# A change to a kernel

A Trainium2 kernel in raw Bass. Each change is traced through the code before it is run; then its result is given, and at the end why.

## The inputs

From the reference program:

~~~python
kernel_name = 'mk_xattn_ffn_d1_seqx_r8_f7d9f7'
~~~

The reference program's inputs, by name, type and shape:

~~~text
x: float32 [4, 256, 256]
ctx_1024: float32 [4, 256, 128]
L0_xattn_in_proj_w: float32 [256, 128]
L0_xattn_conv_w: float32 [256, 4]
L0_xattn_conv_b: float32 [256]
L0_xattn_x_proj_w: float32 [40, 256]
L0_xattn_dt_proj_w: float32 [256, 8]
L0_xattn_dt_proj_b: float32 [256]
L0_xattn_A_log: float32 [256, 16]
L0_xattn_D: float32 [256]
L0_ffn_gate_w: float32 [256, 8]
L0_ffn_w1: float32 [8, 256, 128]
L0_ffn_b1: float32 [8, 128]
L0_ffn_w2: float32 [8, 128, 256]
L0_ffn_b2: float32 [8, 256]
L0_ffn_shared_w1: float32 [256, 256]
L0_ffn_shared_b1: float32 [256]
L0_ffn_shared_w2: float32 [256, 256]
L0_ffn_shared_b2: float32 [256]
~~~

## The kernel

This version passes the check below. Parts that the changes do not touch are left out, as marked.

~~~python
import math
from contextlib import ExitStack
import concourse.bass as bass
from concourse import mybir
F32 = mybir.dt.float32
F32R = mybir.dt.float32r
BF16 = mybir.dt.bfloat16
U32 = mybir.dt.uint32
ALU = mybir.AluOpType
ACT = mybir.ActivationFunctionType
P = 128
LN_EPS = 1e-5
def mamba_xattn_moe_ffn(
    nc: bass.Bass,
    x_in: bass.AP,
    ctx_in: bass.AP,
    in_proj_w: bass.AP,
    conv_w: bass.AP,
    conv_b: bass.AP,
    x_proj_w: bass.AP,
    dt_proj_w: bass.AP,
    dt_proj_b: bass.AP,
# ... lines 23 to 34 left out
):
    B, L, DI = x_in.shape
    DM = ctx_in.shape[2]
    DC = conv_w.shape[1]
    DR = dt_proj_w.shape[1]
    DS = A_log.shape[1]
    NE, D, H = w1.shape
    CH = DI // P
    LT = L // P
    T = B * LT
    PAIRS = B // 2
    BP = B // PAIRS
    W = BP * L
    TP = T // PAIRS
    UNITS = DS * CH
    SUMS = (DS, DS - 2)
    SH = shared_w1.shape[1]
    HC = NE + SH // P
    PAD = DC - 1
    LP = L + PAD + 1
    assert DM == P and D == DI and H == P and W == 512 and CH == 2 and LT == 2
    BC = 2 * DS
    assert BC == 32
    XR = 3 * BC + DR
    with ExitStack() as ctx:
        def sb(name, shape, dt=F32):
            return ctx.enter_context(nc.sbuf_tensor(name, shape, dt))
        def sem(name):
            return ctx.enter_context(nc.semaphore(name))
        NA, NC, ND, NH, NP = 4, 3, 3, 3, 5
        NHID = 4
# ... lines 66 to 80 left out
        xp_nat = sb("xp_nat", [DR + BC, DI])
        xpT = sb("xpT", [P, CH, XR])
        dt_nat = sb("dt_nat", [P, CH, P])
        dtT = sb("dtT", [P, CH, P])
        skip = dt_nat
        ident = sb("ident", [P, P])
        selector = sb("selector", [3 * BC, BC], BF16)
        u = sb("u", [P, PAIRS, CH, W])
        sz = sb("sz", [P, PAIRS, CH, W])
        minus_half = sb("minus_half", [P, T])
        zstat = sb("zstat", [P, T, 6])
        zmv = sb("zmv", [P, T, 2])
        zrstd = sb("zrstd", [P, T])
# ... lines 94 to 112 left out
        xf = ctx_nat[:].rearrange("p (t r) d -> p t (r d)", r=2)
        xfT = sb("xfT", [P, 2, CH, T * P], F32R)
# ... lines 115 to 131 left out
        hc = w_up[:].rearrange("p c j h -> p (c j h)")[:, 0:NP * W].rearrange("p (s w) -> p s w", w=W)
# ... lines 133 to 138 left out
        bank = [ctx.enter_context(nc.psum_tensor(f"bank{i}", [P, 512], F32)) for i in range(8)]
# ... lines 140 to 174 left out
        h_xfT = sem("h_xfT")
        s_hidh = sem("s_hidh")
# ... lines 177 to 185 left out
        s_u = sem("s_u")
# ... lines 187 to 202 left out
        s_delta = sem("s_delta")
# ... lines 204 to 212 left out
        s_hc = sem("s_hc")
        s_y = sem("s_y")
        s_yf = sem("s_yf")
        s_tail = sem("s_tail")
        s_yT = sem("s_yT")
        s_x2 = sem("s_x2")
        s_nst = sem("s_nst")
        s_nmv = sem("s_nmv")
        s_nr = sem("s_nr")
        s_xf = sem("s_xf")
        s_xfT = sem("s_xfT")
        s_xfTe = sem("s_xfTe")
        s_lg = sem("s_lg")
        s_lgT = sem("s_lgT")
        s_lgTe = sem("s_lgTe")
        s_lge = sem("s_lge")
        s_mx = sem("s_mx")
        s_mi = sem("s_mi")
# ... lines 231 to 236 left out
        k_skip = sem("k_skip")
        s_nmr = sem("s_nmr")
        s_up = sem("s_up")
# ... lines 240 to 246 left out
        def as_rows(v):
            return v.rearrange("(c p) -> c p", p=P)
        def chans(v):
            return v.rearrange("(c p) k -> p c k", p=P)
        def batches(ap):
            return ap.rearrange("p (b l) -> p b l", b=BP)
        def conv_out(q, c):
            return p_sum[0][c] if q == 0 else (bank[4], p_m)[c]
        def ctx_out(q):
            return (p_b[0], p_c[1])[q]
        def dt_out(q, c):
            return p_b[c] if q == 0 else (bank[4], p_m)[c]
        def misc(q, g):
            return ((bank[5], bank[6]), (bank[4], bank[7]))[q][g]
        def groups_with(m):
            q, j = divmod(m, HC)
            return q * (NE + 1) + min(j, NE) + 1
        w_blocks = [(w_up[:, c, j:j + 5], w_ups[:, 0, c, j:j + 5], w_ups[:, 1, c, j:j + 5]) for j in (0, 5) for c in range(CH)]
        w_blocks += [(w_dn[:, j:j + 2], w_dns[:, 0, j:j + 2], w_dns[:, 1, j:j + 2]) for j in range(0, HC, 2)]
        UPS = 2 * CH
        def weights_low(engine, queue, k):
            raw, high, low = w_blocks[k]
            queue.wait_ge(h_up if k < UPS else h_dn, k + 1 if k < UPS else k + 1 - UPS)
            engine.tensor_tensor(low, raw, high.bitcast(F32), ALU.subtract).then_inc(e_up if k < UPS else e_dn, 1)
        last_n = hst[:, (PAIRS * DS - 1) % NH]
        assert (PAIRS * DS - 2) * CH % NP + CH <= NP
        def drive_factor(engine, queue, q, c):
            queue.wait_ge(s_delta, q * CH + c + 1)
            engine.tensor_tensor(du[:, q, c, :], delta[:, q, c, :], u[:, q, c, :], ALU.mult).then_inc(s_du, 1)
        block = ctx.enter_context(nc.Block())
        @block.sync
        def _(sp_):
            def load(dst, src, done):
                sp_.dma_start(dst, src).then_inc(done, 16)
            def load_ctx(q):
                load(ctx_nat[:, q * TP:(q + 1) * TP, :], ctx_tok[:, q * TP:(q + 1) * TP, :], l_ctx[q])
# ... lines 283 to 308 left out
        def _(pool):
# ... lines 310 to 316 left out
            for r in range(3):
                nc.gpsimd.affine_select(out=selector[:], in_=selector[:], compare_op=ALU.not_equal, fill=1.0,
                                        base=-BC * r, pattern=[[-1, BC]], channel_multiplier=1).then_inc(k_sel, 1)
                pool.wait_ge(k_sel, r + 1)
            nc.gpsimd.memset(minus_half[:], -0.5).then_inc(k_const, 1)
            nc.gpsimd.iota(experts[:], [[1, NE]], base=0, channel_multiplier=0,
                           allow_small_or_imprecise_dtypes=True).then_inc(k_const, 1)
            nc.gpsimd.memset(gates[:, :, NE:NE + 1], 1.0).then_inc(k_const, 1)
            for slot in decay:
                nc.gpsimd.memset(slot.rearrange("p c (b l) -> p (c b) l", b=BP)[:, :, 0:1], 0.0).then_inc(k_const, 1)
            nc.gpsimd.memset(e_base[:], math.e).then_inc(k_const, 1)
            pool.wait_ge(k_const, 2)
            def rstd(o, var, steps, done):
                nc.gpsimd.tensor_scalar(o, var, LN_EPS, None, ALU.add).then_inc(k_pool, 1)
                pool.wait_ge(k_pool, steps)
                nc.gpsimd.tensor_tensor(o, o, minus_half[:, 0:var.shape[1]], ALU.pow).then_inc(done, 1)
            for q in range(PAIRS):
                pool.wait_ge(s_zmv, (q + 1) * TP)
                rstd(zrstd[:, q * TP:(q + 1) * TP], zmv[:, q * TP:(q + 1) * TP, 1], 3 + q, s_zr)
            pool.wait_ge(s_aneg, 1)
            nc.gpsimd.tensor_scalar(aneg[:], aneg[:], -1.0, None, ALU.mult).then_inc(s_aneg, 1)
            for k in range(UPS):
                weights_low(nc.gpsimd, pool, k)
            pool.wait_ge(e_up, UPS)
            def gate_exp(q):
                pool.wait_ge(s_gd, q + 1)
                pool.wait_ge(k_const, 5 + NA)
                a, b = q * TP, (q + 1) * TP
                nc.gpsimd.tensor_tensor(ge[:, a:b], e_base[:], gd[:, a:b], ALU.pow).then_inc(s_ge, 1)
            def token_rstd(q):
                a, b = q * TP, (q + 1) * TP
                pool.wait_ge(s_nmv, b)
                rstd(nrstd[:, a:b], nmv[:, a:b, 1], 3 + PAIRS + q, s_nr)
            for q in range(PAIRS):
                for n in range(DS):
                    if q == 0 and n == 12:
                        drive_factor(nc.gpsimd, pool, 1, 0)
                    if q == 1 and n == 5:
                        token_rstd(0)
                    k = q * DS + n
                    if k == PAIRS * DS - 1:
                        break
                    for c in range(CH):
                        i = k * CH + c
                        if i == 0:
                            pool.wait_ge(s_first, 1)
                        else:
                            pool.wait_ge(s_h, k + 1)
                        pool.wait_ge(s_cbc, k + 1)
                        if i >= NP:
                            pool.wait_ge(s_y, i - NP + 1)
                        nc.gpsimd.tensor_tensor(hc[:, i % NP, :], hst[:, k % NH, c, :], c_bc[:, k % NC, :], ALU.mult).then_inc(s_hc, 1)
            gate_exp(0)
            for m in range(PAIRS * HC):
                if m == 5:
                    token_rstd(1)
                if m == HC + 1:
                    gate_exp(1)
                pool.wait_ge(s_hid32, m + 1)
                if m >= NHID:
                    pool.wait_ge(s_dn, 2 * groups_with(m - NHID))
                nc.gpsimd.tensor_tensor(hid_low[:, m % NHID, :], hid32[:, m % 2, :], hid_high[:, m % NHID, :].bitcast(F32),
                                        ALU.subtract).then_inc(s_hid, 1)
        @block.scalar
        def _(act):
# ... lines 382 to 385 left out
            act.wait_ge(t_ctx, 1)
            nc.scalar.copy(ctxT[:, 0, 0:BP, PAD:PAD + L], batches(ctx_out(0)[:])).then_inc(h_ctx, 1)
            for c in range(CH):
                act.wait_ge(t_taps, c + 1)
                nc.scalar.copy(w_tapsT[:, 0, c], p_sum[0][c][:].rearrange("p (k d) -> p k d", k=DC)).then_inc(h_taps, 1)
            def silu_u(q, c):
                act.wait_ge(s_xc, q * CH + c + 1)
                act.wait_ge(e_cols, 1)
                nc.scalar.activation(u[:, q, c, :], conv_out(q, c)[:], ACT.Silu, bias=cb[:, c:c + 1]).then_inc(s_u, 1)
            def silu_z(t):
                q = t // TP
                b, c = divmod(t - q * TP, LT)
                nc.scalar.activation(sz[:, q, c, b * L:(b + 1) * L], x[:, t, :], ACT.Silu, scale=zrstd[:, t:t + 1],
                                     bias=znmr[:, t:t + 1]).then_inc(s_sz, 1)
            def dt_rows(q):
                act.wait_ge(s_xd, q + 1)
                if q:
                    act.wait_ge(s_v, q * CH)
                nc.scalar.copy(xdt[3 * BC:XR, :], p_m[3 * BC:XR, :]).then_inc(s_xdt, 1)
            def softplus_abs(q, c):
                act.wait_ge(s_v, q * CH + c + 1)
                if q:
                    act.wait_ge(s_delta, c + 1)
                nc.scalar.activation(sp[:, c, :], dt_out(q, c)[:], ACT.Abs, bias=dtb[:, c:c + 1]).then_inc(s_abs, 1)
            def bc_high(q):
                nc.scalar.copy(bc3[:, q, :], p_m[0:3 * BC, :]).then_inc(s_hi, 1)
            def bc_middle(q):
                act.wait_ge(s_rest, q + 1)
                nc.scalar.copy(bc3[0:2 * BC, q, :], bc_rest[:]).then_inc(s_mid, 1)
            def positive(q, c):
                act.wait_ge(s_v, q * CH + c + 1)
                act.wait_ge(s_delta, c + 1)
                nc.scalar.activation(vpos[:, c, :], dt_out(q, c)[:], ACT.Relu, bias=dtb[:, c:c + 1]).then_inc(s_vpos, 1)
            def norm_scale(q):
                a = q * TP
                act.wait_ge(s_nmr, 1)
                for t in range(TP):
                    nc.scalar.activation(xf[:, t, :], x[:, a + t, :], ACT.Identity, scale=nrstd[:, a + t:a + t + 1],
                                         bias=nnmr[:, t:t + 1]).then_inc(s_xf, 1)
            def logits_out(q):
                act.wait_ge(s_lgT, q + 1)
                if q:
                    act.wait_ge(s_lg, q)
                nc.scalar.copy(lgT, misc(q, 1)[0:NE, :]).then_inc(s_lgTe, 1)
            def gatesT_out(q):
                act.wait_ge(s_gT, q + 1)
                act.wait_ge(s_tail, 2)
                nc.scalar.copy(gatesT[:, q * W:(q + 1) * W], misc(1, q)[0:NE + 1, :]).then_inc(s_gTe, 1)
            def softplus_exp(q, c):
                act.wait_ge(s_abs, q * CH + c + 1)
                nc.scalar.activation(sp[:, c, :], sp[:, c, :], ACT.Exp, scale=-1.0).then_inc(s_ex, 1)
            def softplus_log(q, c):
                act.wait_ge(s_ex, q * CH + c + 1)
                nc.scalar.activation(sp[:, c, :], sp[:, c, :], ACT.Ln, bias=1.0).then_inc(s_ln, 1)
            def weights_high(k):
                raw, high, low = w_blocks[k]
                act.wait_ge(l_dn, 32)
                nc.scalar.copy(high, raw).then_inc(h_dn, 1)
            def spread_C(q, n):
                k = q * DS + n
                act.wait_ge(s_C, k + 1)
                if k >= NC:
                    act.wait_ge(s_hc, (k - NC + 1) * CH)
                nc.scalar.copy(c_bc[:, k % NC, :], p_c[k % 2][:]).then_inc(s_cbc, 1)
            def xfT_out(q, c):
                act.wait_ge(s_xfT, q * CH + c + 1)
                nc.scalar.copy(xfT[:, 0, c, q * W:(q + 1) * W], misc(q, c)[:]).then_inc(h_xfT, 1)
            silu_u(0, 0)
            silu_u(0, 1)
            act.wait_ge(s_z, 1)
            for t in range(TP):
# ... lines 457 to 471 left out
            for q in range(PAIRS):
                for n in range(DS):
                    for c in range(CH):
                        k = q * DS + n
                        if n == 0:
                            act.wait_ge(s_delta, q * CH + c + 1)
                        if k >= NA:
                            act.wait_ge(s_h, k - NA + 1)
# ... lines 480 to 500 left out
                    if q == 1 and n in (1, 2, 3, 4, 5):
                        weights_high(UPS + n - 1)
                    if q == 1 and n == 9:
                        norm_scale(0)
                    if q == 1 and n in (12, 13):
                        xfT_out(0, n - 12)
            logits_out(0)
            nc.scalar.preload_act_table_set("silu_and_others")
            act.wait_ge(s_h, PAIRS * DS - NA + 1)
            for t in range(TP, T):
                silu_z(t)
            nc.scalar.preload_act_table_set("gelu_and_others")
            act.wait_ge(s_delta, PAIRS * CH)
            for q in range(PAIRS):
                for j in range(HC):
                    m = q * HC + j
                    act.wait_ge(s_up, m + 1)
                    if m >= NHID:
                        act.wait_ge(s_dn, 2 * groups_with(m - NHID))
                    nc.scalar.activation(hid_high[:, m % NHID, :], p_up[m % 3][:], ACT.Gelu, bias=b1T[:, j:j + 1]).then_inc(s_hidh, 1)
                    if m >= 2:
                        act.wait_ge(s_hid, m - 1)
                    nc.scalar.activation(hid32[:, m % 2, :], p_up[m % 3][:], ACT.Gelu, bias=b1T[:, j:j + 1]).then_inc(s_hid32, 1)
                    if q == 0 and j in (6, 7):
                        xfT_out(1, j - 6)
                    if (q, j) == (0, 9):
                        logits_out(1)
                    if (q, j) in ((0, 4), (1, 3)):
                        gatesT_out(q)
        @block.vector
        def _(dve):
            nc.vector.memset(dt_nat[:], 0.0).then_inc(k_zero, 1)
            dve.wait_ge(l_win, 32)
            for c in range(CH):
                for k in range(DC):
                    nc.vector.tensor_scalar(w_taps[:, c, k, :], w_in[:, c, :], cw[:, c, k:k + 1], None, ALU.mult).then_inc(s_taps, 1)
            def ctx_low(q):
                dve.wait_ge(h_ctx, q + 1)
                ours = slice(q * BP, (q + 1) * BP)
                nc.vector.tensor_tensor(ctxT[:, 1, ours, PAD:PAD + L], batches(ctx_out(q)[:]),
                                        ctxT[:, 0, ours, PAD:PAD + L].bitcast(F32), ALU.subtract).then_inc(e_ctx, 1)
            ctx_low(0)
            for c in range(CH):
                dve.wait_ge(h_taps, c + 1)
                nc.vector.tensor_tensor(w_tapsT[:, 1, c], p_sum[0][c][:].rearrange("p (k d) -> p k d", k=DC),
                                        w_tapsT[:, 0, c].bitcast(F32), ALU.subtract).then_inc(e_taps, 1)
            dve.wait_ge(t_xp, 1)
            xpt = p_c[0][:, 0:CH * (DR + BC)].rearrange("p (c r) -> p c r", c=CH)
# ... lines 549 to 554 left out
            def norm_z(q):
                a, b = q * TP, (q + 1) * TP
                dve.wait_ge(l_x[q], 16)
                for t in range(a, b):
                    nc.vector.bn_stats(zstat[:, t, :], x[:, t, :]).then_inc(s_zst, 1)
                for t in range(a, b):
                    dve.wait_ge(s_zst, t + 1)
                    nc.vector.bn_aggr(zmv[:, t, :], zstat[:, t, :]).then_inc(s_zmv, 1)
            def norm_z_offset(q):
                a, b = q * TP, (q + 1) * TP
                dve.wait_ge(s_zr, q + 1)
                nc.vector.scalar_tensor_tensor(znmr[:, a:b], zmv[:, a:b, 0], -1.0, zrstd[:, a:b], ALU.mult,
                                               ALU.mult).then_inc(s_z, 1)
            def bc_rests(q):
                dve.wait_ge(s_hi, q + 1)
                if q:
                    dve.wait_ge(s_bc3, q)
                nc.vector.tensor_tensor(bc_rest[:], p_m[0:2 * BC, :], bc3[0:2 * BC, q, :], ALU.subtract).then_inc(s_rest, 1)
            def bc_low(q):
                dve.wait_ge(s_mid, q + 1)
                third = bc3[BC:2 * BC, q, :]
                nc.vector.tensor_tensor(third, bc_rest[BC:2 * BC, :], third, ALU.subtract).then_inc(s_bc3, 1)
            def positive(q, c):
                dve.wait_ge(s_abs, q * CH + c + 1)
                nc.vector.tensor_scalar(vpos[:, c, :], dt_out(q, c)[:], dtb[:, c:c + 1], 0.0, ALU.add, ALU.max).then_inc(s_vpos, 1)
            def softplus_end(q, c):
                dve.wait_ge(s_ln, q * CH + c + 1)
                dve.wait_ge(s_vpos, q * CH + c + 1)
                nc.vector.tensor_tensor(delta[:, q, c, :], vpos[:, c, :], sp[:, c, :], ALU.add).then_inc(s_delta, 1)
            def drive(k):
                q, n = divmod(k, DS)
                if n == 0:
                    dve.wait_ge(s_du, (q + 1) * CH)
                dve.wait_ge(s_B, k + 1)
                if k >= ND:
                    dve.wait_ge(s_h, k - ND + 1)
                nc.vector.tensor_tensor(dbu[:, k % ND], du[:, q], p_b[n % 2][:].unsqueeze(1).to_broadcast([P, CH, W]),
                                        ALU.mult).then_inc(s_dbu, 1)
            def scan(k):
                dve.wait_ge(s_dbu, k + 1)
                dve.wait_ge(s_decay, (k + 1) * CH)
                if k >= NH:
                    dve.wait_ge(s_hc, (k - NH + 1) * CH)
                nc.vector.tensor_tensor_scan(*(slot.rearrange("p c w -> p (c w)") for slot in (
                    hst[:, k % NH], decay[k % NA], dbu[:, k % ND])), 0.0, ALU.mult, ALU.add).then_inc(s_h, 1)
            def drive_first(c):
                dve.wait_ge(s_du, c + 1)
                dve.wait_ge(s_B, 1)
                nc.vector.tensor_tensor(dbu[:, 0, c], du[:, 0, c], p_b[0][:], ALU.mult).then_inc((s_drive1, s_dbu)[c], 1)
            def scan_first(c):
                dve.wait_ge((s_drive1, s_dbu)[c], 1)
                dve.wait_ge(s_decay, c + 1)
                nc.vector.tensor_tensor_scan(hst[:, 0, c], decay[0][:, c], dbu[:, 0, c], 0.0, ALU.mult,
                                             ALU.add).then_inc((s_first, s_h)[c], 1)
            def finish_y(q):
                dve.wait_ge(s_y, sum(SUMS[:q + 1]) * CH)
                dve.wait_ge(s_sz, (q + 1) * TP)
                if q:
                    dve.wait_ge(s_yT, q * TP)
                for c in range(CH):
                    if q:
                        dve.wait_ge(s_tail, 2)
                        nc.vector.tensor_tensor(yt[:, c, :], p_sum[q][c][:], last_n[:, c, :], ALU.add).then_inc(s_tail, 1)
                        dve.wait_ge(s_tail, 3 + c)
                    nc.vector.tensor_tensor(yt[:, c, :], yt[:, c, :] if q else p_sum[q][c][:], sz[:, q, c, :],
                                            ALU.mult).then_inc(s_yf, 1)
            def last_product():
                n_last = PAIRS * DS - 1
                dve.wait_ge(s_cbc, n_last + 1)
                dve.wait_ge(s_h, n_last + 1)
                nc.vector.tensor_tensor(last_n, last_n, c_bc[:, n_last % NC, :].unsqueeze(1).to_broadcast([P, CH, W]),
                                        ALU.mult).then_inc(s_tail, 1)
            def last_sum():
                i = (PAIRS * DS - 2) * CH
                dve.wait_ge(s_hc, i + CH)
                dve.wait_ge(s_tail, 1)
                nc.vector.tensor_tensor(last_n, last_n, hc[:, i % NP:i % NP + CH, :], ALU.add).then_inc(s_tail, 1)
            def residual(q, g):
                t = q * TP + 2 * g
                dve.wait_ge(s_yT, t + 2)
                nc.vector.tensor_tensor(x[:, t:t + 2, :], x[:, t:t + 2, :], misc(q, g)[:].rearrange("p (t d) -> p t d", t=2),
                                        ALU.add).then_inc(s_x2, 1)
            def norm(q):
                a, b = q * TP, (q + 1) * TP
                dve.wait_ge(s_x2, b // 2)
                for t in range(a, b):
                    nc.vector.bn_stats(nstat[:, t, :], x[:, t, :]).then_inc(s_nst, 1)
                for t in range(a, b):
                    dve.wait_ge(s_nst, t + 1)
                    nc.vector.bn_aggr(nmv[:, t, :], nstat[:, t, :]).then_inc(s_nmv, 1)
            def norm_offset(q):
                a, b = q * TP, (q + 1) * TP
                dve.wait_ge(s_nr, q + 1)
                nc.vector.scalar_tensor_tensor(nnmr[:], nmv[:, a:b, 0], -1.0, nrstd[:, a:b], ALU.mult,
                                               ALU.mult).then_inc(s_nmr, 1)
            def norm_scale(q):
                a, b = q * TP, (q + 1) * TP
                dve.wait_ge(s_nr, q + 1)
                for t in range(a, b):
                    nc.vector.tensor_scalar(xf[:, t - a, :], x[:, t, :], nmv[:, t, 0:1], nrstd[:, t:t + 1], ALU.subtract,
                                            ALU.mult).then_inc(s_xf, 1)
            def xfT_low(q, c):
                dve.wait_ge(h_xfT, q * CH + c + 1)
                ours = slice(q * W, (q + 1) * W)
                nc.vector.tensor_tensor(xfT[:, 1, c, ours], misc(q, c)[:], xfT[:, 0, c, ours].bitcast(F32),
                                        ALU.subtract).then_inc(s_xfTe, 1)
            def top2(q):
                a, b = q * TP, (q + 1) * TP
                dve.wait_ge(s_lg, q + 1)
                nc.vector.tensor_copy(lg[:, a:b, :], misc(q, 1)[:, 0:TP * NE].rearrange("p (t e) -> p t e", t=TP)).then_inc(s_lge, 1)
                dve.wait_ge(s_lge, q + 1)
                for t in range(a, b):
                    nc.vector.max(mx[:, t, :], lg[:, t, :]).then_inc(s_mx, 1)
                for t in range(a, b):
                    dve.wait_ge(s_mx, t + 1)
                    nc.vector.max_index(mi[:, t, :], mx[:, t, :], lg[:, t, :]).then_inc(s_mi, 1)
                nc.vector.tensor_tensor(gd[:, a:b], mx[:, a:b, 1], mx[:, a:b, 0], ALU.subtract).then_inc(s_gd, 1)
                dve.wait_ge(s_mi, b)
                nc.vector.tensor_copy(mif[:, a:b, :], mi[:, a:b, 0:2]).then_inc(s_g, 1)
            def gate(q):
                a, b = q * TP, (q + 1) * TP
                g = 8 * q
                dve.wait_ge(s_ge, q + 1)
                nc.vector.tensor_scalar(gs[:, a:b], ge[:, a:b], 1.0, None, ALU.add).then_inc(s_g, 1)
                dve.wait_ge(s_g, g + 2)
                nc.vector.reciprocal(g12[:, a:b, 0], gs[:, a:b]).then_inc(s_g, 1)
                dve.wait_ge(s_g, g + 3)
                nc.vector.tensor_tensor(g12[:, a:b, 1], ge[:, a:b], g12[:, a:b, 0], ALU.mult).then_inc(s_g, 1)
                dve.wait_ge(k_const, 4)
                for r in range(2):
                    nc.vector.tensor_tensor(hot[:, a:b, r, :], experts[:].unsqueeze(1).to_broadcast([P, TP, NE]),
                                            mif[:, a:b, r:r + 1].to_broadcast([P, TP, NE]), ALU.is_equal).then_inc(s_g, 1)
                    dve.wait_ge(s_g, g + 5 + r)
                for r in range(2):
                    nc.vector.tensor_tensor(hot[:, a:b, r, :], hot[:, a:b, r, :],
                                            g12[:, a:b, r:r + 1].to_broadcast([P, TP, NE]), ALU.mult).then_inc(s_g, 1)
                dve.wait_ge(s_g, g + 8)
                nc.vector.tensor_tensor(gates[:, a:b, 0:NE], hot[:, a:b, 0, :], hot[:, a:b, 1, :], ALU.add).then_inc(s_gates, 1)
            norm_z(0)
            dve.wait_ge(e_cols, 1)
            for c in range(CH):
                nc.vector.tensor_scalar(skip[:, c], ident[:], dsk[:, c:c + 1], None, ALU.mult).then_inc(k_skip, 1)
            norm_z_offset(0)
            dve.wait_ge(l_gw, 16)
            nc.vector.tensor_copy(gws[:, 0], gw[:]).then_inc(h_gw, 1)
            dve.wait_ge(h_gw, 1)
            nc.vector.tensor_tensor(gws[:, 1], gw[:], gws[:, 0].bitcast(F32), ALU.subtract).then_inc(e_gw, 1)
            dve.wait_ge(t_ctx, 2)
            nc.vector.tensor_copy(ctxT[:, 0, BP:B, PAD:PAD + L], batches(ctx_out(1)[:])).then_inc(h_ctx, 1)
# ... lines 704 to 722 left out
            for q in range(PAIRS):
                for n in range(DS):
# ... lines 725 to 731 left out
                    if q == 0:
                        if n == 7:
                            bc_rests(1)
                        if n == 13:
                            bc_low(1)
                        if n in (10, 12):
                            softplus_end(1, n // 2 - 5)
                        if n == 14:
                            drive_factor(nc.vector, dve, 1, 1)
                    if q == 1:
                        if n == 2:
                            finish_y(0)
                        if n == 3:
                            residual(0, 0)
                            residual(0, 1)
                        if n == 4:
                            norm(0)
                        if n == 6:
                            norm_offset(0)
                        if n in (12, 13):
                            xfT_low(0, n - 12)
            last_product()
            weights_low(nc.vector, dve, UPS)
            top2(0)
            last_sum()
            weights_low(nc.vector, dve, UPS + 1)
            finish_y(1)
            gate(0)
            for q in range(PAIRS):
                dve.wait_ge(s_gates, q + 1)
                for j in range(NE + 1):
                    if q == 0 and j in (0, 4, 5):
                        weights_low(nc.vector, dve, UPS + 2 + max(j - 3, 0))
                    for t in range(TP):
                        m = (q * (NE + 1) + j) * 2 + t // 2
                        dve.wait_ge(s_dn, m + 1)
                        tile = q * TP + t
                        done = (q * (NE + 1) + j) * TP + t
                        if j:
                            dve.wait_ge(s_acc, done - TP + 1)
                        po = p_o[m % 3][:, (t % 2) * D:(t % 2 + 1) * D]
                        if j < NE:
                            nc.vector.scalar_tensor_tensor(x[:, tile, :], po, gates[:, tile, j:j + 1], x[:, tile, :],
                                                           ALU.mult, ALU.add).then_inc(s_acc, 1)
                        else:
                            nc.vector.tensor_tensor(x[:, tile, :], x[:, tile, :], po, ALU.add).then_inc(s_acc, 1)
                    if q == 0:
                        if j == 1:
                            residual(1, 0)
                            residual(1, 1)
                        if j == 2:
                            norm(1)
                        if j == 3:
                            norm_scale(1)
                        if j in (5, 6):
                            xfT_low(1, j - 5)
                        if j == 7:
                            top2(1)
                        if j == NE:
                            gate(1)
        @block.tensor
        def _(pe):
            def transpose(o, i):
                n = i.shape[0]
                return nc.tensor.transpose(o, i, ident[0:n, 0:n])
            def split_matmul(o, left, right, start=True, stop=True):
                nc.tensor.matmul(o, left[0], right[0], start=start, stop=False)
                nc.tensor.matmul(o, left[0], right[1], start=False, stop=False)
                return nc.tensor.matmul(o, left[1], right[0], start=False, stop=stop)
            def transpose_ctx(q):
                pe.wait_ge(l_ctx[q], 16)
                for t in range(TP):
                    last = transpose(ctx_out(q)[:, t * P:(t + 1) * P], ctx_nat[:, q * TP + t, :])
                last.then_inc(t_ctx, 1)
            pe.wait_ge(k_ident, 1)
            for _ in range(6):
                last = nc.tensor.matmul(p_m[:, 0:P], ident[:], ident[:], start=True, stop=True)
            last.then_inc(k_warm, 1)
            transpose_ctx(0)
            for c in range(CH):
                for k in range(DC):
                    pe.wait_ge(s_taps, c * DC + k + 1)
                    last = transpose(p_sum[0][c][:, k * P:(k + 1) * P], w_taps[:, c, k, :])
                last.then_inc(t_taps, 1)
            pe.wait_ge(l_xp, 16)
            for c in range(CH):
                last = transpose(p_c[0][:, c * (DR + BC):(c + 1) * (DR + BC)], xp_nat[:, c * P:(c + 1) * P])
            last.then_inc(t_xp, 1)
            pe.wait_ge(l_dt, 16)
            pe.wait_ge(l_vec, 80)
# ... lines 822 to 825 left out
            def convolve(q, c):
                pe.wait_ge(e_ctx, q + 1)
                pe.wait_ge(e_taps, c + 1)
                if q == 1 and c == 1:
                    pe.wait_ge(s_rest, 1)
                    pe.wait_ge(s_xdt, 1)
                ours = slice(q * BP, (q + 1) * BP)
                for k in range(DC):
                    last = split_matmul(conv_out(q, c)[:], [w_tapsT[:, r, c, k, :] for r in range(2)],
                                        [ctxT[:, r, ours, k:k + L] for r in range(2)], start=(k == 0), stop=(k == DC - 1))
                last.then_inc(s_xc, 1)
            def project(q):
                pe.wait_ge(s_u, (q + 1) * CH)
                if q == 0:
                    pe.wait_ge(e_xp, 4)
                    pe.wait_ge(e_cols, 1)
                for c in range(CH):
                    last = nc.tensor.matmul(p_m[0:XR, :], xpT[:, c, :], u[:, q, c, :], start=(c == 0), stop=(c == CH - 1))
                last.then_inc(s_xd, 1)
            def dt_project(q, c):
                pe.wait_ge(s_xdt, q + 1)
                if q == 1 and c == 1:
                    pe.wait_ge(s_rest, q + 1)
                nc.tensor.matmul(dt_out(q, c)[:], dtT[3 * BC:XR, c, :], xdt[3 * BC:XR, :], start=True,
                                 stop=True).then_inc(s_v, 1)
            def spread(k):
                q, n = divmod(k, DS)
                if n == 0:
                    pe.wait_ge(s_bc3, q + 1)
                    pe.wait_ge(k_sel, 3)
                if k < 2:
                    pe.wait_ge(s_vpos, k + 1)
                else:
                    pe.wait_ge(s_dbu, k - 1)
                nc.tensor.matmul(p_b[n % 2][:], selector[:, n:n + 1].to_broadcast([3 * BC, P]), bc3[:, q, :], start=True,
                                 stop=True).then_inc(s_B, 1)
                if k >= 2:
                    pe.wait_ge(s_cbc, k - 1)
                elif k == 0:
                    pe.wait_ge(e_xp, 4)
                else:
                    pe.wait_ge(e_ctx, 2)
                nc.tensor.matmul(p_c[k % 2][:], selector[:, DS + n:DS + n + 1].to_broadcast([3 * BC, P]), bc3[:, q, :],
                                 start=True, stop=True).then_inc(s_C, 1)
            def start_sum(q):
                pe.wait_ge(k_skip, CH)
                for c in range(CH):
                    if q:
                        pe.wait_ge(s_abs, q * CH + c + 1)
                    nc.tensor.matmul(p_sum[q][c][:], skip[:, c], u[:, q, c, :], start=True, stop=False)
            def sum_n(i):
                q, n, c = i // UNITS, i % UNITS // CH, i % CH
                pe.wait_ge(s_hc, i + 1)
                nc.tensor.matmul(p_sum[q][c][:], ident[:], hc[:, i % NP, :], start=False,
                                 stop=(n == SUMS[q] - 1)).then_inc(s_y, 1)
            def transpose_y(q, g):
                pe.wait_ge(s_yf, (q + 1) * CH)
                for h in range(2):
                    for c in range(CH):
                        last = transpose(misc(q, g)[:, h * D + c * P:h * D + (c + 1) * P],
                                         yt[:, c, (2 * g + h) * P:(2 * g + h + 1) * P])
                    last.then_inc(s_yT, 1)
            def transpose_xf(q, c):
                pe.wait_ge(s_xf, (q + 1) * TP)
                for t in range(TP):
                    last = transpose(misc(q, c)[:, t * P:(t + 1) * P], xf[:, t, c * P:(c + 1) * P])
                last.then_inc(s_xfT, 1)
            def logits(q):
                pe.wait_ge(s_xfTe, (q + 1) * CH)
                pe.wait_ge(e_gw, 1)
                for c in range(CH):
                    last = split_matmul(misc(q, 1)[0:NE, :], [gws[:, r, c, :] for r in range(2)],
                                        [xfT[:, r, c, q * W:(q + 1) * W] for r in range(2)], start=(c == 0),
                                        stop=(c == CH - 1))
                last.then_inc(s_lgT, 1)
            def transpose_logits(q):
                pe.wait_ge(s_lgTe, q + 1)
                for t in range(TP):
                    last = transpose(misc(q, 1)[:, t * NE:(t + 1) * NE], lgT[:, t * P:(t + 1) * P])
                last.then_inc(s_lg, 1)
            def transpose_gates(q):
                pe.wait_ge(s_gates, q + 1)
                pe.wait_ge(*((s_lge, PAIRS) if q else (s_x2, TP // 2 + 1)))
                for t in range(TP):
                    last = transpose(misc(1, q)[0:NE + 1, t * P:(t + 1) * P], gates[:, q * TP + t, :])
                last.then_inc(s_gT, 1)
            def up(q, j):
                m = q * HC + j
                if m == 0:
                    pe.wait_ge(e_up, UPS)
                if j == 0:
                    pe.wait_ge(s_xfTe, (q + 1) * CH)
                if m >= 3:
                    pe.wait_ge(s_hid32, m - 2)
                elif m == 0:
                    pe.wait_ge(s_xfTe, CH)
                else:
                    pe.wait_ge(s_dbu, PAIRS * DS - 2 + m)
                for c in range(CH):
                    last = split_matmul(p_up[m % 3][:], [w_ups[:, r, c, j, :] for r in range(2)],
                                        [xfT[:, r, c, q * W:(q + 1) * W] for r in range(2)], start=(c == 0),
                                        stop=(c == CH - 1))
                last.then_inc(s_up, 1)
            convolve(0, 0)
            convolve(0, 1)
# ... lines 931 to 937 left out
            spread(1)
            start_sum(0)
            for k in range(PAIRS * DS + 1):
                if k + 2 < PAIRS * DS:
                    spread(k + 2)
                if k == PAIRS * DS - 1:
                    transpose_logits(0)
                if 0 <= k - PAIRS * DS + 1 < 2:
                    up(0, k - PAIRS * DS + 2)
                if 2 <= k < PAIRS * DS:
                    for c in range(CH):
                        sum_n((k - 2) * CH + c)
                q, n = divmod(k, DS)
                if q == 0:
                    if n == 4:
                        project(1)
# ... lines 954 to 957 left out
                if q == 1:
                    if n == 2:
                        transpose_y(0, 0)
                        transpose_y(0, 1)
                    if n == 9:
                        transpose_xf(0, 0)
                        transpose_xf(0, 1)
                    if n == 13:
                        logits(0)
                    if n == 14:
                        up(0, 0)
            def down(q, j):
                if q == 0 and j == 0:
                    pe.wait_ge(s_cbc, PAIRS * DS)
                if q == 0 and j == 1:
                    pe.wait_ge(s_lge, 1)
                if q == 0:
                    pe.wait_ge(e_dn, min(j // 2 + 1, HC // 2))
                chunks = [j] if j < NE else list(range(NE, HC))
                if j == NE:
                    pe.wait_ge(l_b2, 32)
                    pe.wait_ge(s_gTe, q + 1)
                banks = [(q * (NE + 1) + j) * 2 + g for g in range(2)]
                for jj in chunks:
                    pe.wait_ge(s_hid, q * HC + jj + 1)
                    for m, g in zip(banks, range(2)):
                        if m >= 3 and jj == chunks[0]:
                            pe.wait_ge(s_acc, 2 * (m - 2))
                        for h in range(2):
                            t = 2 * g + h
                            po = p_o[m % 3][:, h * D:(h + 1) * D]
                            if jj == NE:
                                nc.tensor.matmul(po, gatesT[:, (q * TP + t) * P:(q * TP + t + 1) * P], b2a[:],
                                                 start=(h == 0), stop=False)
                            slot = (q * HC + jj) % NHID
                            last = split_matmul(po, [part[:, slot, t * P:(t + 1) * P] for part in (hid_high, hid_low)],
                                                [w_dns[:, r, jj, :] for r in range(2)], start=(j < NE),
                                                stop=(j < NE or (jj == chunks[-1] and h == 1)))
                        if jj == chunks[-1]:
                            last.then_inc(s_dn, 1)
            for q in range(PAIRS):
                for j in range(NE):
# ... lines 1000 to 1002 left out
                    if q == 0:
# ... lines 1004 to 1006 left out
                        if j == 2:
                            transpose_gates(0)
                        if j == 4:
                            pe.wait_ge(s_gTe, 1)
                            transpose_xf(1, 0)
                            transpose_xf(1, 1)
                        if j == 7:
                            logits(1)
                            up(1, 0)
                            transpose_logits(1)
                            up(1, 1)
                    if q == 1 and j == 0:
                        transpose_gates(1)
                down(q, NE)
_INS = ['x', 'ctx_1024', 'L0_xattn_in_proj_w', 'L0_xattn_conv_w', 'L0_xattn_conv_b', 'L0_xattn_x_proj_w',
# ... lines 1022 to 1024 left out
_OUTS = [((4, 256, 256), 'float32')]
def kernel(**inputs):
# ... lines 1027 to 1032 left out
    for name in _INS:
        a = _np.ascontiguousarray(inputs[name])
        arrays[f"in_{name}_dram"] = a
        args.append(nc.dram_tensor(f"in_{name}_dram", a.shape, _mybir.dt.from_np(a.dtype), kind="ExternalInput").ap())
    for i, (shape, dtype) in enumerate(_OUTS):
        dt = _mybir.dt.from_np(_np.dtype(dtype))
        args.append(nc.dram_tensor(f"out_{i}_dram", shape, dt, kind="ExternalOutput").ap())
# ... lines 1040 to 1044 left out
~~~

## The check

Each version is built for the chip and then run in the instruction-level simulator with its race detector on. The run must end, and the outputs must be finite and agree with the reference within bounds. A version can fail by a data race, a semaphore race, a deadlock, NaN or inf, wrong values, a read of memory that it has not written, or a refusal by the build. The simulator fills memory that was never written with NaN and refuses most reads of bytes that still belong to an earlier tile.

## Change 1, to the kernel above

~~~diff
--- before.py
+++ after.py
@@ -47,7 +47,7 @@
     W = BP * L
     TP = T // PAIRS
     UNITS = DS * CH
-    SUMS = (DS, DS - 2)
+    SUMS = (DS, DS - 3)
     SH = shared_w1.shape[1]
     HC = NE + SH // P
     PAD = DC - 1
@@ -84,6 +84,7 @@
         dtT = sb("dtT", [P, CH, P])
         skip = dt_nat
         ident = sb("ident", [P, P])
+        minus_ident = sb("minus_ident", [P, P], F32R)
         selector = sb("selector", [3 * BC, BC], BF16)
         u = sb("u", [P, PAIRS, CH, W])
         sz = sb("sz", [P, PAIRS, CH, W])
@@ -221,6 +222,7 @@
         s_nr = sem("s_nr")
         s_xf = sem("s_xf")
         s_xfT = sem("s_xfT")
+        s_xfl = sem("s_xfl")
         s_xfTe = sem("s_xfTe")
         s_lg = sem("s_lg")
         s_lgT = sem("s_lgT")
@@ -269,7 +271,7 @@
             queue.wait_ge(h_up if k < UPS else h_dn, k + 1 if k < UPS else k + 1 - UPS)
             engine.tensor_tensor(low, raw, high.bitcast(F32), ALU.subtract).then_inc(e_up if k < UPS else e_dn, 1)
         last_n = hst[:, (PAIRS * DS - 1) % NH]
-        assert (PAIRS * DS - 2) * CH % NP + CH <= NP
+        assert (PAIRS * DS - 2) * CH % NP + CH <= NP and (PAIRS * DS - 3) * CH % NP + CH <= NP
         def drive_factor(engine, queue, q, c):
             queue.wait_ge(s_delta, q * CH + c + 1)
             engine.tensor_tensor(du[:, q, c, :], delta[:, q, c, :], u[:, q, c, :], ALU.mult).then_inc(s_du, 1)
@@ -349,8 +351,8 @@
                 rstd(nrstd[:, a:b], nmv[:, a:b, 1], 3 + PAIRS + q, s_nr)
             for q in range(PAIRS):
                 for n in range(DS):
-                    if q == 0 and n == 12:
-                        drive_factor(nc.gpsimd, pool, 1, 0)
+                    if q == 0 and n in (12, 13):
+                        drive_factor(nc.gpsimd, pool, 1, n - 12)
                     if q == 1 and n == 5:
                         token_rstd(0)
                     k = q * DS + n
@@ -366,8 +368,11 @@
                         if i >= NP:
                             pool.wait_ge(s_y, i - NP + 1)
                         nc.gpsimd.tensor_tensor(hc[:, i % NP, :], hst[:, k % NH, c, :], c_bc[:, k % NC, :], ALU.mult).then_inc(s_hc, 1)
+            weights_low(nc.gpsimd, pool, UPS)
             gate_exp(0)
             for m in range(PAIRS * HC):
+                if m in (2, 4, 6, 8):
+                    weights_low(nc.gpsimd, pool, UPS + m // 2)
                 if m == 5:
                     token_rstd(1)
                 if m == HC + 1:
@@ -447,6 +452,9 @@
                 if k >= NC:
                     act.wait_ge(s_hc, (k - NC + 1) * CH)
                 nc.scalar.copy(c_bc[:, k % NC, :], p_c[k % 2][:]).then_inc(s_cbc, 1)
+            def xfT_low(q, c):
+                act.wait_ge(s_xfl, q * CH + c + 1)
+                nc.scalar.copy(xfT[:, 1, c, q * W:(q + 1) * W], misc(q, c)[:]).then_inc(s_xfTe, 1)
             def xfT_out(q, c):
                 act.wait_ge(s_xfT, q * CH + c + 1)
                 nc.scalar.copy(xfT[:, 0, c, q * W:(q + 1) * W], misc(q, c)[:]).then_inc(h_xfT, 1)
@@ -504,13 +512,15 @@
                         norm_scale(0)
                     if q == 1 and n in (12, 13):
                         xfT_out(0, n - 12)
+                    if q == 1 and n in (14, 15):
+                        xfT_low(0, n - 14)
             logits_out(0)
             nc.scalar.preload_act_table_set("silu_and_others")
             act.wait_ge(s_h, PAIRS * DS - NA + 1)
+            act.wait_ge(s_delta, PAIRS * CH)
             for t in range(TP, T):
                 silu_z(t)
             nc.scalar.preload_act_table_set("gelu_and_others")
-            act.wait_ge(s_delta, PAIRS * CH)
             for q in range(PAIRS):
                 for j in range(HC):
                     m = q * HC + j
@@ -523,6 +533,8 @@
                     nc.scalar.activation(hid32[:, m % 2, :], p_up[m % 3][:], ACT.Gelu, bias=b1T[:, j:j + 1]).then_inc(s_hid32, 1)
                     if q == 0 and j in (6, 7):
                         xfT_out(1, j - 6)
+                    if q == 0 and j in (7, 8):
+                        xfT_low(1, j - 7)
                     if (q, j) == (0, 9):
                         logits_out(1)
                     if (q, j) in ((0, 4), (1, 3)):
@@ -613,9 +625,9 @@
                     dve.wait_ge(s_yT, q * TP)
                 for c in range(CH):
                     if q:
-                        dve.wait_ge(s_tail, 2)
+                        dve.wait_ge(s_tail, 3)
                         nc.vector.tensor_tensor(yt[:, c, :], p_sum[q][c][:], last_n[:, c, :], ALU.add).then_inc(s_tail, 1)
-                        dve.wait_ge(s_tail, 3 + c)
+                        dve.wait_ge(s_tail, 4 + c)
                     nc.vector.tensor_tensor(yt[:, c, :], yt[:, c, :] if q else p_sum[q][c][:], sz[:, q, c, :],
                                             ALU.mult).then_inc(s_yf, 1)
             def last_product():
@@ -624,11 +636,12 @@
                 dve.wait_ge(s_h, n_last + 1)
                 nc.vector.tensor_tensor(last_n, last_n, c_bc[:, n_last % NC, :].unsqueeze(1).to_broadcast([P, CH, W]),
                                         ALU.mult).then_inc(s_tail, 1)
-            def last_sum():
-                i = (PAIRS * DS - 2) * CH
-                dve.wait_ge(s_hc, i + CH)
-                dve.wait_ge(s_tail, 1)
-                nc.vector.tensor_tensor(last_n, last_n, hc[:, i % NP:i % NP + CH, :], ALU.add).then_inc(s_tail, 1)
+            def last_sums():
+                for step, k in enumerate((PAIRS * DS - 3, PAIRS * DS - 2)):
+                    i = k * CH
+                    dve.wait_ge(s_hc, i + CH)
+                    dve.wait_ge(s_tail, 1 + step)
+                    nc.vector.tensor_tensor(last_n, last_n, hc[:, i % NP:i % NP + CH, :], ALU.add).then_inc(s_tail, 1)
             def residual(q, g):
                 t = q * TP + 2 * g
                 dve.wait_ge(s_yT, t + 2)
@@ -653,11 +666,6 @@
                 for t in range(a, b):
                     nc.vector.tensor_scalar(xf[:, t - a, :], x[:, t, :], nmv[:, t, 0:1], nrstd[:, t:t + 1], ALU.subtract,
                                             ALU.mult).then_inc(s_xf, 1)
-            def xfT_low(q, c):
-                dve.wait_ge(h_xfT, q * CH + c + 1)
-                ours = slice(q * W, (q + 1) * W)
-                nc.vector.tensor_tensor(xfT[:, 1, c, ours], misc(q, c)[:], xfT[:, 0, c, ours].bitcast(F32),
-                                        ALU.subtract).then_inc(s_xfTe, 1)
             def top2(q):
                 a, b = q * TP, (q + 1) * TP
                 dve.wait_ge(s_lg, q + 1)
@@ -691,6 +699,7 @@
                 dve.wait_ge(s_g, g + 8)
                 nc.vector.tensor_tensor(gates[:, a:b, 0:NE], hot[:, a:b, 0, :], hot[:, a:b, 1, :], ALU.add).then_inc(s_gates, 1)
             norm_z(0)
+            nc.vector.tensor_scalar(minus_ident[:], ident[:], -1.0, None, ALU.mult).then_inc(k_skip, 1)
             dve.wait_ge(e_cols, 1)
             for c in range(CH):
                 nc.vector.tensor_scalar(skip[:, c], ident[:], dsk[:, c:c + 1], None, ALU.mult).then_inc(k_skip, 1)
@@ -736,8 +745,6 @@
                             bc_low(1)
                         if n in (10, 12):
                             softplus_end(1, n // 2 - 5)
-                        if n == 14:
-                            drive_factor(nc.vector, dve, 1, 1)
                     if q == 1:
                         if n == 2:
                             finish_y(0)
@@ -748,20 +755,14 @@
                             norm(0)
                         if n == 6:
                             norm_offset(0)
-                        if n in (12, 13):
-                            xfT_low(0, n - 12)
             last_product()
-            weights_low(nc.vector, dve, UPS)
             top2(0)
-            last_sum()
-            weights_low(nc.vector, dve, UPS + 1)
+            last_sums()
             finish_y(1)
             gate(0)
             for q in range(PAIRS):
                 dve.wait_ge(s_gates, q + 1)
                 for j in range(NE + 1):
-                    if q == 0 and j in (0, 4, 5):
-                        weights_low(nc.vector, dve, UPS + 2 + max(j - 3, 0))
                     for t in range(TP):
                         m = (q * (NE + 1) + j) * 2 + t // 2
                         dve.wait_ge(s_dn, m + 1)
@@ -783,8 +784,6 @@
                             norm(1)
                         if j == 3:
                             norm_scale(1)
-                        if j in (5, 6):
-                            xfT_low(1, j - 5)
                         if j == 7:
                             top2(1)
                         if j == NE:
@@ -835,11 +834,13 @@
                                         [ctxT[:, r, ours, k:k + L] for r in range(2)], start=(k == 0), stop=(k == DC - 1))
                 last.then_inc(s_xc, 1)
             def project(q):
-                pe.wait_ge(s_u, (q + 1) * CH)
                 if q == 0:
                     pe.wait_ge(e_xp, 4)
                     pe.wait_ge(e_cols, 1)
+                else:
+                    pe.wait_ge(s_u, PAIRS * CH)
                 for c in range(CH):
+                    pe.wait_ge(s_u, q * CH + c + 1)
                     last = nc.tensor.matmul(p_m[0:XR, :], xpT[:, c, :], u[:, q, c, :], start=(c == 0), stop=(c == CH - 1))
                 last.then_inc(s_xd, 1)
             def dt_project(q, c):
@@ -868,7 +869,7 @@
                 nc.tensor.matmul(p_c[k % 2][:], selector[:, DS + n:DS + n + 1].to_broadcast([3 * BC, P]), bc3[:, q, :],
                                  start=True, stop=True).then_inc(s_C, 1)
             def start_sum(q):
-                pe.wait_ge(k_skip, CH)
+                pe.wait_ge(k_skip, 1 + CH)
                 for c in range(CH):
                     if q:
                         pe.wait_ge(s_abs, q * CH + c + 1)
@@ -888,8 +889,13 @@
             def transpose_xf(q, c):
                 pe.wait_ge(s_xf, (q + 1) * TP)
                 for t in range(TP):
-                    last = transpose(misc(q, c)[:, t * P:(t + 1) * P], xf[:, t, c * P:(c + 1) * P])
+                    last = nc.tensor.matmul(misc(q, c)[:, t * P:(t + 1) * P], xf[:, t, c * P:(c + 1) * P], ident[:],
+                                            is_transpose=True, start=(t == 0), stop=(t == TP - 1))
                 last.then_inc(s_xfT, 1)
+            def subtract_high(q, c):
+                pe.wait_ge(h_xfT, q * CH + c + 1)
+                nc.tensor.matmul(misc(q, c)[:], minus_ident[:], xfT[:, 0, c, q * W:(q + 1) * W], start=False,
+                                 stop=True, skip_group_check=True).then_inc(s_xfl, 1)
             def logits(q):
                 pe.wait_ge(s_xfTe, (q + 1) * CH)
                 pe.wait_ge(e_gw, 1)
@@ -941,10 +947,11 @@
                 if k + 2 < PAIRS * DS:
                     spread(k + 2)
                 if k == PAIRS * DS - 1:
+                    up(0, 0)
                     transpose_logits(0)
                 if 0 <= k - PAIRS * DS + 1 < 2:
                     up(0, k - PAIRS * DS + 2)
-                if 2 <= k < PAIRS * DS:
+                if 2 <= k < PAIRS * DS - 1:
                     for c in range(CH):
                         sum_n((k - 2) * CH + c)
                 q, n = divmod(k, DS)
@@ -962,10 +969,10 @@
                     if n == 9:
                         transpose_xf(0, 0)
                         transpose_xf(0, 1)
-                    if n == 13:
+                    if n in (11, 12):
+                        subtract_high(0, n - 11)
+                    if n == 14:
                         logits(0)
-                    if n == 14:
-                        up(0, 0)
             def down(q, j):
                 if q == 0 and j == 0:
                     pe.wait_ge(s_cbc, PAIRS * DS)
@@ -1010,6 +1017,8 @@
                             pe.wait_ge(s_gTe, 1)
                             transpose_xf(1, 0)
                             transpose_xf(1, 1)
+                        if j in (5, 6):
+                            subtract_high(1, j - 5)
                         if j == 7:
                             logits(1)
                             up(1, 0)
~~~

### Trace

1. Hunks in order.
- SUMS becomes (16, 13); `minus_ident` [128,128] F32R is added (512 bytes per partition); semaphore `s_xfl` is added; the assert is widened.
- Pool: `drive_factor(1, 1)` at n=13; all five low halves of w_dn, one before `gate_exp(0)` and four at m=2, 4, 6, 8.
- ACT: new `xfT_low` at n=14, 15 and at j=7, 8; the `s_delta` wait moves up.
- DVE: `s_tail` thresholds move; `last_sums` makes two steps; `xfT_low`, the weights and one drive factor leave; `minus_ident` is written.
- PE: `project` waits per c; `start_sum` waits for 3; `transpose_xf` has explicit flags; `subtract_high` is added; `logits(0)` moves to n=14 and `up(0, 0)` to k=31; `sum_n` stops one trip earlier.

2. Sum counts. With `2 <= k < PAIRS * DS - 1` the last trip is k=30, giving i=56, 57 (q=1, n=12). `stop=(n == SUMS[q] - 1)` is true at 12. `s_y` ends at 58, and `finish_y(1)` waits for (16+13)*2 = 58. Pool's last product is i=61 and waits `s_y` >= 57. PE reaches `sum_n` for i=56, 57 before `logits(0)` in that trip, so Pool is not starved.

3. The hc slots. k=29 uses i=58, 59, slots 3, 4; k=30 uses i=60, 61, slots 0, 1. No later product reuses 3 or 4. `last_sums` waits `s_hc` 60, then 62, and Pool makes exactly 62. Terms 29, 30 and 31 reach `last_n`, terms 16 to 28 the bank. All sixteen are counted once.

4. `s_tail`. `last_product` gives 1. The sums wait 1, 2 and leave 3. `finish_y(1)` waits 3, adds to 4, waits 4; for c=1 it adds to 5 and waits 5. All are DVE increments in sequence. Does `act.wait_ge(s_tail, 2)` in `gatesT_out` now admit a write during the second sum? It also waits `s_gT`, which follows `s_gates`, issued by DVE after `finish_y(1)` waited for 5. The second sum is finished by then.

5. `minus_ident`. Its write reads `ident` before the `e_cols` wait. DVE has already passed `ctx_low(0)`, whose `h_ctx` follows `t_ctx`, which follows PE's `k_ident` wait. `k_skip` is now 1 + 2 = 3, and `start_sum` waits `1 + CH` = 3, so PE sees the write long before `subtract_high`. Both operands there are F32R and the output is 512 fp32 columns, one bank.

6. Written bits. `transpose_xf` makes four 128-column transposes, `start` only at t=0. The Trainium skill's PSUM page says first_mm clears the bits of the whole bank over the written quadrants, a write without it overwrites where the bit is clear, and an fp32 transpose sets its bits. So t=1..3 overwrite and afterwards all 512 bits are set. `start=False` in `subtract_high` adds `-high` everywhere. Had every transpose kept start=True, only the last 128 columns would accumulate; that is not this code. Operand order is in.T @ identity, as before. The result is x - high, with high already rounded, so the subtraction is exact.

7. Does another matmul clear bits in between? For q=0 the banks are 5 and 6, at k=25, then 27 and 28. Bank definitions are left out; the waits indicate p_up[0] on a bank freed by `s_xfTe` and p_o[2] on one freed by `s_lge`, both later. For q=1, banks 4 and 7 are written at j=4, then 5 and 6; `transpose_gates(0)` is at j=2 and its reader is closed by `pe.wait_ge(s_gTe, 1)`.

8. Bank sharing. ACT reads bank 5 in `xfT_out`, then `h_xfT`; PE accumulates, then `s_xfl`; ACT reads again, then `s_xfTe`. `logits` and `up` wait for `s_xfTe`. The chain is closed in each direction.

9. Deadlock in the scan loop. PE at k=27 waits `h_xfT` 1, made by ACT at the end of k=28. PE has then issued spread(29), so `s_C` is 30. ACT at 28 needs `s_h` >= 25, and scan(24) is free of PE. At k=28 PE has `s_C` 31 and waits for ACT k=29. A same-trip `spread_C(q, n)` needs 30; one trip ahead needs 31. Only two trips ahead would cycle. The call is in the left-out lines; its (q, n) signature points to the same trip.
ACT k=31 needs `s_hc` 58 for c_bc, from Pool k=28, free of `logits(0)`. `xfT_low(0, 1)` needs `s_xfl` 2 from PE k=28. `logits(0)` at k=30 then receives `s_xfTe` 2, and `up(0, 0)` follows at k=31 before `up(0, 1)`, keeping `s_up` order.

10. Deadlock in the FFN. PE j=5 waits `h_xfT` 3 from ACT m=6: `s_up` 7, `s_dn` 2*3 = 6 (down 2 done), `s_hid` 5. PE j=6 waits 4 from ACT m=7: `s_dn` 8 (down 3), `s_hid` 6. ACT `xfT_low(1, 0)` at m=7 needs `s_xfl` 3, from j=5; `xfT_low(1, 1)` at m=8 needs 4, from j=6. ACT m=8 needs up(0,8), whose call is left out, but up(0,9) must precede up(1,0) at j=7. `logits(1)` at j=7 gets `s_xfTe` 4.

11. Low weights on Pool. down(0,2) needs `e_dn` 2, made before Pool's m=2; down 4 needs 3, at m=4; down 6 needs 4; down 8 needs 5, at m=8. Each down also needs the matching hid, issued later on Pool, so no cycle arises. `h_dn` reaches 5 in ACT n=1..5. The storage of w_dns is left out.

12. Pool's `drive_factor(1, 1)` at n=13 waits `s_delta` 4, from DVE n=12. Pool has by then published 26 in `s_hc`; DVE's scans near 12 to 15 need at most 26. `drive(16)` waits `s_du` 4, both halves coming from Pool.

13. Removed DVE waits on `h_xfT`. `norm_scale(1)` overwrites xf, read by PE `transpose_xf(0, *)`. `top2(0)` waits `s_lg`, which PE raises after the transposes, so the overwrite is ordered. In `project`, `s_u` 1 covers u for c=0 and 2 for c=1; q=1 waits 4 first.

14. Weighing. No printed line yields a fault. The riskiest new access is the accumulation of `subtract_high` over transposed data; `start=(t == 0)` and `pe.wait_ge(h_xfT, q * CH + c + 1)` close it. What remains open is left-out aliasing, the 512 bytes and the place of `spread_C`. The forecast is a pass.

Verdict before the run: it passes the check (chance of passing: 79 in 100).

### Result

The version passed the check.

## Why change 1 passed

A near version failed with a data race:

~~~text
PsumBankConflict: PSUM bank conflict (core 0): Activation READ(bank5) and the earlier PE WRITE(bank5) both use PSUM bank 5, partitions 0-31, and nothing orders them: the earlier instruction is PE instruction #249 and engine Activation is only synchronized with PE instructions through #243.
Prior Instruction I-2007 :  PE Matmult out=[dt.float32@bank5_set:[[512, 128], [1, 512]]] in=[dt.float32r@xfT_set+1024:[[4096, 128], [1, 512]], dt.float32r@w_ups_set+3840:[[5120, 128], [1, 128]]] start_tensor_calc=False stop_tensor_calc=True tile_size=(128, 128) tile_position=(0, 0)  update:S[s_up]++1
[cut]
~~~

From that version to this one:

~~~diff
--- before.py
+++ after.py
@@ -948,4 +948,5 @@
                     spread(k + 2)
                 if k == PAIRS * DS - 1:
+                    up(0, 0)
                     transpose_logits(0)
                 if 0 <= k - PAIRS * DS + 1 < 2:
@@ -973,6 +974,4 @@
                     if n == 14:
                         logits(0)
-                    if n == 15:
-                        up(0, 0)
             def down(q, j):
                 if q == 0 and j == 0:
~~~

The easiest break is the move of `up(0, 0)`. `s_up` is only a count: for m=0 ACT waits `s_up` 1 and reads `p_up[0]`, whichever `up` raised it. In trip k=31 the condition `0 <= k - PAIRS * DS + 1 < 2` issues `up(0, 1)`. This version puts `up(0, 0)` above it, so 1 means bank of m=0 and 2 means bank of m=1.

The near version called `up(0, 0)` at `if n == 15:`, the end of the same trip. `up(0, 1)` then raised `s_up` to 1 first. Its message fits: the PE matmul reads w_ups offset 3840 = 2560 + 1280, which is r=1, c=1, j=0, the last of `up(0, 0)`, and it writes bank5. ACT is synchronized only through PE #243; each `up` has 6 matmuls, so #243 is likely the last of `up(0, 1)` and #249 the last of `up(0, 0)`. The ACT read is likely the first Gelu of m=0.

The rule comes from the code and the message: where a reader waits for one more increment before each buffer that it reads, a shared counter orders it only if increments come in the reader's order. The Trainium skill's PSUM page says two engines on one bank and quadrant must be kept apart.

The trace in hindsight. Step 9 decided it: `up(0, 0)` "follows at k=31 before `up(0, 1)`, keeping `s_up` order". It is one clause, and step 14 ranks `subtract_high` as the riskiest access instead.

One statement is false. Step 9: "scan(24) is free of PE"; `scan(24)` waits `s_dbu` 25, whose `drive(24)` waits `s_B` 25 from PE's `spread(24)`. That was issued at k=22, so the absence of a cycle there stands.

Steps 7, 9, 10 and 11 leaned on left-out lines: the bank map, the `spread_C` call, the calls of `up(0, j)` and the storage of w_dns. The pass settles these for the simulator; the message confirms bank5 for `up(0, 0)`. Chip behaviour of the accumulation onto transposes is not run.

To carry over. When a call that raises a shared counting semaphore is moved, list every other call that raises it in the same trip, and check that the increments still arrive in the order in which the waiting engine reads the buffers.
